# A change to a kernel

A Trainium2 kernel in raw Bass. Each change is traced through the code before it is run; then its result is given, and at the end why.

## The inputs

The reference program's inputs, by name, type and shape:

~~~text
L0_attn_Z_in: float32 [4, 256, 256]
L0_attn_A_l: float32 [32, 32]
L0_attn_r_l: float32 [1]
L0_attn_B_l: float32 [32, 32]
L0_attn_C_l: float32 [32, 32]
L0_ffn_rn_pre1: float32 [256]
L0_ffn_rn_pre2: float32 [256]
L0_ffn_rn_post1: float32 [256]
L0_ffn_rn_post2: float32 [256]
L0_ffn_rn_post: float32 [256]
L0_ffn_w_gate: float32 [256, 1024]
L0_ffn_w_up: float32 [256, 1024]
L0_ffn_w_down: float32 [1024, 256]
L0_ffn_router_w: float32 [256, 8]
L0_ffn_router_scale: float32 [256]
L0_ffn_per_expert_scale: float32 [8]
L0_ffn_we_gate: float32 [8, 256, 128]
L0_ffn_we_up: float32 [8, 256, 128]
L0_ffn_we_down: float32 [8, 128, 256]
L1_attn_w_dkv: float32 [128, 256]
L1_attn_w_q: float32 [256, 256]
L1_attn_w_uk: float32 [256, 128]
L1_attn_w_uv: float32 [256, 128]
L1_attn_w_o: float32 [256, 256]
L1_ffn_wg: float32 [256, 8]
L1_ffn_w1: float32 [8, 128, 256]
L1_ffn_w2: float32 [8, 256, 128]
~~~

## The kernel

This version passes the check below. Parts that the changes do not touch are left out, as marked.

~~~python
from collections import namedtuple
from contextlib import ExitStack
import concourse.bass as bass
from concourse import mybir
F32 = mybir.dt.float32
F32R = mybir.dt.float32r
U32 = mybir.dt.uint32
ALU = mybir.AluOpType
ACT = mybir.ActivationFunctionType
AX = mybir.AxisListType
P = 128
D = 256
# ... lines 13 to 15 left out
BLK = BT * P
KC = D // P
E = 8
J0 = 8
U0 = J0 + E
U1 = E
# ... lines 22 to 25 left out
HEADS = 16
HD = D // HEADS
SLOT = 32
SEQ = 256
LAG = 2
STAGES = ["ffn0", "attn0", "ffn0", "ffn1", "attn1", "ffn1"]
NORMS = [(0, 0), (0, 1), (1, 0), (2, 0), (1, 1), (2, 1), (3, 0), (3, 1), (4, 0), (4, 1), (5, 0), (5, 1)]
HOSTED = (1, 2)
BY_ACT = 7
WA = 2 * D + 2 * P + D + D + 2 * D
W_Q, W_C, W_K, W_V, W_O = 0, 2 * D, 3 * D, 4 * D, 5 * D
PAIRS = HEADS // 2
PAIR = 2 * HD
K_ROWS = 3 * PAIR
ONE_COL = K_ROWS + 4
GROUP = 4
TURN = 7
SUM = 14
OUT_STEPS = (28, 30, 33, 35, 37, 39)
V_STEPS = (25, 41)
# ... lines 46 to 59 stand in the diff
            return ctx.enter_context(nc.sbuf_tensor(name, shape, dt))
        def sem(name):
            return ctx.enter_context(nc.semaphore(name))
        ps = ctx.enter_context(nc.psum_tensor("ps", [P, 8, 512], F32))
        x = sb("x", [P, TILES, D])
        z2 = sb("z", [P, 2, BT, D])
        zh = sb("zh", [P, KC, BLK], F32R)
        zl = sb("zl", [P, KC, BLK], F32R)
        w1_h = sb("w1_h", [P, E, 2 * D], F32R)
        w1_l = sb("w1_l", [P, E, 2 * D], F32R)
        NST = 2
        stage = sb("stage", [P, NST, 3 * D])
        stage1 = stage
        wr_raw = sb("wr_raw", [P, 2, KC, E])
        wr_h = sb("wr_h", [P, 2, KC, P], F32R)
        wr_l = sb("wr_l", [P, 2, KC, P], F32R)
        pre_c = sb("pre_c", [P, 3, KC])
        post_b = sb("post_b", [P, 3 * D + E])
        ident = sb("ident", [P, P])
        cap_c = sb("cap_c", [P, 1])
        iota_b = sb("iota_b", [P, BT * E])
        gel = sb("gel", [P, 2, BLK])
        act32 = sb("act32", [P, 2, BLK])
        ah = sb("ah", [P, NA, BLK], F32R)
        al = sb("al", [P, NA, BLK], F32R)
# ... lines 85 to 98 left out
        small = sb("small", [SA, BLK])
# ... lines 100 to 115 left out
        a0 = sb("a0", [SA, 3 * SA])
        r0c = sb("r0c", [P, 1])
        m0 = sb("m0", [P, 2, P])
        pt = sb("pt", [SA, SA])
        mt = macc[:, :, :].rearrange("p (s c) d -> p s c d", c=2)
        att = comb[:, :, :].rearrange("p (s c) d -> p s c d", c=2)
        with ExitStack() as first:
            def sb0(name, shape, dt=F32R):
                return first.enter_context(nc.sbuf_tensor(name, shape, dt))
            w0u_h = sb0("w0u_h", [P, U0, KC, 2, P])
            w0u_l = sb0("w0u_l", [P, U0, KC, 2, P])
            w0d_h = sb0("w0d_h", [P, U0, D])
            w0d_l = sb0("w0d_l", [P, U0, D])
        wa_h = sb("wa_h", [P, WA], F32R)
        wa_l = sb("wa_l", [P, WA], F32R)
        bias = sb("bias", [P, 3 * P])
        ch = sb("ch", [P, BLK], F32R)
        cl = sb("cl", [P, BLK], F32R)
        qh = sb("qh", [P, 2, BLK], F32R)
        ql = sb("ql", [P, 2, BLK], F32R)
# ... lines 136 to 143 stand in the diff
        wa_raw = va[:, :, :, :].rearrange("p t h s -> p (t h s)")[:, 0:WA]
        rows_raw = pbt[:, :, :, :].rearrange("p g j q -> p (g j q)")[K_ROWS:P, 0:2 * SEQ]
        ot = [b[:, :, :].rearrange("p s (g q) -> p (s g) q", q=SEQ) for b in (gel, act32)]
# ... lines 147 to 152 stand in the diff
        x_in_s = [sem(f"x_loaded{b}") for b in range(3)]
        ident_s = sem("ident_loaded")
        pre_s = sem("pre_weights_loaded")
        const_s = sem("consts_loaded")
        stage_s = [sem(f"stage_loaded{i}") for i in range(NST)]
        out_s = sem("out_stored")
        x_half_s = sem("x_first_tiles_done")
        setup_pool = sem("setup_pool")
        wr_split = sem("router_split")
        w_hi = sem("weights_hi")
        w_lo = sem("weights_lo")
        bn_s = sem("ln_stats")
        mv_s = sem("ln_mean_var")
        zse_s = sem("ln_var_eps")
        zs_s = sem("ln_scale")
        mean_n_s = sem("ln_mean_negated")
        shift_z_s = sem("ln_shift")
        z_s = sem("z_ready")
        zt_s = sem("zt_ready")
        zh_s = sem("zh_ready")
# ... lines 173 to 193 left out
        rms_e_s = sem("rms_eps_added")
        rd_s = sem("dense_rms_ready")
        rm_s = sem("moe_rms_ready")
        rc_s = sem("sum_rms_ready")
        dn_s = sem("dense_normed")
        mn_s = sem("moe_normed")
        comb_s = sem("sum_ready")
        fin_s = sem("ffn_out_ready")
        x_s = [sem(f"x_done{b}") for b in range(2)]
        a0_set = sem("attn0_setup")
        pt_ps_s = sem("attn0_bc_in_psum")
        mt_ps_s = sem("attn0_mt_in_psum")
        px_ps_s = sem("attn0_px_in_psum")
        mt_s = sem("attn0_mt")
        px_s = sem("attn0_px")
        sc_ps_s = sem("attn0_scores_in_psum")
        att_s = sem("attn0_relu")
        attz_s = sem("attn0_corner")
        xz_s = sem("attn0_xz")
        o0_s = sem("attn0_out_in_psum")
# ... lines 214 to 225 stand in the diff
        wah_s = sem("attn1_weights_hi")
        wal_s = sem("attn1_weights_lo")
        q_ps = sem("q_in_psum")
        qh_s = sem("q_hi")
        ql_s = sem("q_lo")
        c_ps = sem("ckv_in_psum")
        ch_s = sem("ckv_hi")
        cl_s = sem("ckv_lo")
        k_ps = sem("k_in_psum")
        kh_s = sem("k_hi")
        kl_s = sem("k_lo")
        v_ps = sem("v_in_psum")
        v_s = sem("v_ready")
        s_ps = sem("scores_in_psum")
        sm_s = sem("scores_biased")
        shz_s = sem("shift_constants")
        shh_s = sem("shift_hi")
        shl_s = sem("shift_lo")
        sht_ps = sem("shift_t_in_psum")
        sht_s = sem("shift_t_ready")
        t_ps = sem("scores_t_in_psum")
# ... lines 247 to 259 left out
        plan, blocks = [], {"ffn0": 0, "ffn1": 0, "attn1": 0}
        chain = [(s, kind) for s, kind in enumerate(stages) if kind != "attn0"]
# ... lines 262 to 281 left out
        def units(st, b, kind):
            return {"ffn0": U0, "ffn1": U1}[kind] * ({"ffn0": st.d0, "ffn1": st.d1}[kind] + b * (st.kind == kind))
        def before(st, b):
            return st.kind if b else st.before
        attn1_p = [st.p for st in plan if st.kind == "attn1"][0]
        blocks_before_attn1 = [st.d1 for st in plan if st.kind == "attn1"][0] if "attn1" in stages else 0
        def prepare_at(st, b):
            return 5 if b == 0 else 4
        last_ffn0 = max(st.s for st in plan if st.kind == "ffn0")
# ... lines 291 to 302 left out
        def head(hd):
            return hd // 2 % SLOTS, hd % 2
        def pair_scores(gp):
            bank = ps[:, gp % 2, :]
            return bank[:, 0:SEQ], bank[:, SEQ:2 * SEQ], ps[:, MISC_BANK, 0:SEQ]
        def turned_bank(hd):
            return 3 + hd % 2
        def out_bank(n, t):
            return PV_BANK if t and n == 3 else OUT_BANK
        @block.sync
        def _(sp):
            def load_x(b):
                parts = 1 if b else 2
                for i in range(parts):
                    lo, hi = BT * b + BT * i // parts, BT * b + BT * (i + 1) // parts
                    sp.dma_start(x[:, lo:hi, :], x_in[P * lo:P * hi, :].rearrange("(t p) d -> p t d", p=P))\
                      .then_inc(x_in_s[2 * i + b], 16)
            def store(lo, hi):
                sp.dma_start(out[P * lo:P * hi, :].rearrange("(t p) d -> p t d", p=P), x[:, lo:hi, :]).then_inc(out_s, 16)
            def write(b, m, kind):
                hi, lo, hi_s, lo_s = ((qh, ql, qh_s, ql_s), (kh, kl, kh_s, kl_s))[kind]
                sp.wait_ge(hi_s, 2 * b + m + 1)
                sp.wait_ge(lo_s, 2 * b + m + 1)
                for i, src in enumerate((hi, lo)):
# ... lines 327 to 340 stand in the diff
                for part, hl in enumerate((0, 0, 1)):
# ... lines 342 to 348 stand in the diff
                    sp.wait_ge(w_lo, u - NST + 1)
                src, n = (w0[u], 3 * D) if u < U0 else (w1[u - U0], 2 * D)
                sp.dma_start(stage[:, u % NST, 0:n], src).then_inc(stage_s[u % NST], 16)
                if u == NST - 1:
                    load_x(1)
            if "attn1" in stages:
                for b in range(2):
                    sp.wait_ge(x_s[b], last_ffn0 + 1)
# ... lines 357 to 365 stand in the diff
                    read(h)
                for m, kind in ((0, 0), (0, 1), (1, 0), (1, 1)):
                    write(1, m, kind)
                for h in range(4, 8):
                    read(h)
            sp.wait_ge(x_s[0], len(stages))
            store(0, BT)
            sp.wait_ge(x_half_s, 1)
            store(BT, BT + 2)
            sp.wait_ge(x_s[1], len(stages))
            store(BT + 2, TILES)
            sp.wait_ge(out_s, 48)
        @block.gpsimd
        def _(pool):
# ... lines 380 to 385 stand in the diff
                if p >= norms:
                    return
                kind = stages[NORMS[p][0]]
                if kind == "ffn0":
                    mul, add = 1.0 + RMS_EPS, RMS_EPS * LN_EPS
                else:
                    mul, add = 1.0, LN_EPS
                pool.wait_ge(mv_s, p + 1)
                if p:
                    pool.wait_ge(zs_s, p)
                nc.gpsimd.tensor_scalar(zs_e[:, :], mv[:, :, 1], mul, add, ALU.mult, ALU.add).then_inc(zse_s, 1)
                pool.wait_ge(zse_s, p + 1)
                if p:
                    pool.wait_ge(z_s, p)
                if p >= BY_ACT:
                    nc.gpsimd.tensor_scalar(mean_n[:, :], mv[:, :, 0], -1.0, None, ALU.mult).then_inc(mean_n_s, 1)
                nc.gpsimd.tensor_tensor(zs[:, :], zs_e[:, :], half[:, :], ALU.pow).then_inc(zs_s, 1)
                if p >= BY_ACT:
                    pool.wait_ge(mean_n_s, p - BY_ACT + 1)
                    pool.wait_ge(zs_s, p + 1)
                    nc.gpsimd.tensor_tensor(shift_z[:, :], mean_n[:, :], zs[:, :], ALU.mult).then_inc(shift_z_s, 1)
            def rms(i, squares, ready, fb, mul, add):
                pool.wait_ge(squares, fb + 1)
                nc.gpsimd.tensor_scalar(ssq_e[:, i, :], ssq[:, i, :], mul, add, ALU.mult, ALU.add).then_inc(rms_e_s, 1)
                state["rms"] += 1
                pool.wait_ge(rms_e_s, state["rms"])
                nc.gpsimd.tensor_tensor(rinv[:, i, :], ssq_e[:, i, :], half[:, :], ALU.pow).then_inc(ready, 1)
            def moe_rms(fb):
                rms(1, msq_s, rm_s, fb, 1.0 / D, RMS_EPS)
            def sum_rms(fb):
                rms(2, csq_s, rc_s, fb, 4.0 / D, 4.0 * RMS_EPS)
            def hidden_lo(st, b):
                for c in range(U1):
                    n = U1 * (st.k + b) + c
                    slot = (U0 * f0 + n) % NA
                    pool.wait_ge(ah1_s, n + 1)
                    if n >= NA:
                        pool.wait_ge(down1_s, n - NA + 1)
                    nc.gpsimd.tensor_tensor(al[:, slot, :], act32[:, n % 2, :], ah[:, slot, :].bitcast(F32),
                                            ALU.subtract).then_inc(al1_s, 1)
                    if before(st, b) == "ffn0" and c == 1:
                        moe_rms(f0 - 1)
                    if before(st, b) == "ffn0" and c == 4:
                        sum_rms(f0 - 1)
                    if c == prepare_at(st, b):
                        ln_scale(norm(st, b) + 1)
                    if st.k + b == 1 and c >= U1 - WL and "attn1" in stages:
                        i = c - (U1 - WL)
                        cols = slice(i * WA // WL, (i + 1) * WA // WL)
                        if i == 0:
                            pool.wait_ge(wah_s, 1)
                        nc.gpsimd.tensor_tensor(wa_l[:, cols], wa_raw[:, cols], wa_h[:, cols].bitcast(F32),
                                                ALU.subtract).then_inc(wal_s, 1)
            def mask(hd):
                pool.wait_ge(exp_s, hd + 1)
# ... lines 441 to 453 stand in the diff
                    if st.kind == "ffn1":
                        hidden_lo(st, b)
                    elif st.kind == "ffn0":
                        fb = st.k + b
                        if fb:
                            moe_rms(fb - 1)
                            sum_rms(fb - 1)
                        ln_scale(fb * 2 if fb else 1)
                        rms(0, dsq_s, rd_s, fb, 1.0 / D, RMS_EPS)
                        if hosted(fb) is not None:
# ... lines 464 to 474 stand in the diff
                if st.kind == "ffn1" and st.k == 0 and "attn1" in stages:
                    pool.wait_ge(wal_s, WL)
                    nc.gpsimd.memset(va[:, :, :, :], 0.0).then_inc(wal_s, 1)
                    pool.wait_ge(wal_s, WL + 1)
                    nc.gpsimd.memset(va[:, :, :, HD:HD + 1], 1.0).then_inc(wal_s, 1)
                    nc.gpsimd.memset(shift[:, :, :, :], 0.0).then_inc(shz_s, 1)
                    pool.wait_ge(shz_s, 1)
                    nc.gpsimd.memset(shift[:, :, :, ONE_COL:ONE_COL + 1], 1.0).then_inc(shz_s, 1)
        @block.tensor
        def _(pe):
            def split3(o, lh, ll, rh, rl, start, stop, **kw):
                pe.matmul(o, lh, rh, start=start, stop=False, **kw)
                pe.matmul(o, ll, rh, start=False, stop=False, **kw)
                return pe.matmul(o, lh, rl, start=False, stop=stop, **kw)
            def transposes(p):
                pe.wait_ge(z_s, p + 1)
                if p == attn1_p + 1:
                    for done in (qh_s, ql_s):
                        pe.wait_ge(done, 2)
# ... lines 494 to 521 left out
            def block_start(st, b):
# ... lines 523 to 526 left out
                if before(st, b) != "attn1":
# ... lines 528 to 574 left out
            def down0(n):
# ... lines 576 to 580 left out
                if c == J0 and fb == 0 and "attn0" in stages:
                    pe.wait_ge(a0_set, 3)
                if c == J0:
                    pe.wait_ge(tk, TK * routed["ffn0", fb] + 1)
                    if hosted(fb) is not None:
                        pe.wait_ge(x_s[hosted(fb)], 2)
# ... lines 587 to 597 left out
            def ffn1(st):
                k = st.k
                for b in range(2):
                    for c in range(U1):
                        n, fb = U1 * (k + b) + c, k + b
                        last_out = before(st, b) == "attn1"
# ... lines 604 to 633 left out
            def down1(n):
                c, slot = n % U1, (U0 * f0 + n) % NA
# ... lines 636 to 638 left out
                if "attn1" in stages and n == U1 * 2:
                    pe.wait_ge(yt_s, 8)
                for t in range(BT):
                    mm = split3(ps[:, 6 - 2 * (n % 2) + t // 2, (t % 2) * D:(t % 2 + 1) * D],
                                ah[:, slot, t * P:(t + 1) * P], al[:, slot, t * P:(t + 1) * P],
                                w1_h[:, c, D:], w1_l[:, c, D:], True, True)
                mm.then_inc(down1_s, 1)
            def attn1(st):
# ... lines 647 to 654 left out
                pe.wait_ge(acc_s, E * f0 + U1 * st.d1 - 1)
# ... lines 656 to 665 left out
                for s in range(4 * HEADS + SUM):
                    if s < 4 * HEADS:
                        scores(s)
                    if TURN <= s < 4 * HEADS + TURN:
                        scores_t(s - TURN)
# ... lines 671 to 709 left out
                    pe.wait_ge(kl_s, 2)
                w = W_K + m * P
                split3(ps[:, k_bank(b, m), :], wa_h[:, w:w + P], wa_l[:, w:w + P], ch[:, :], cl[:, :], True, True)\
                    .then_inc(k_ps, 1)
            def project_v(n):
                if n == 1:
                    pe.wait_ge(qh_s, 1)
                    pe.wait_ge(ql_s, 1)
                elif n == 2:
                    pe.wait_ge(qh_s, 4)
                    pe.wait_ge(ql_s, 4)
                elif n == 3:
                    pe.wait_ge(yt_s, 2)
                for i in range(2):
                    t = 2 * (n % 2) + i
                    mm = split3(ps[:, v_bank(n), i * D:(i + 1) * D], ch[:, t * P:(t + 1) * P],
                                cl[:, t * P:(t + 1) * P], wa_h[:, W_V:W_V + D], wa_l[:, W_V:W_V + D], True, True)
                mm.then_inc(v_ps, 1)
            def scores(hd):
                gp, e = divmod(hd, 2)
# ... lines 730 to 737 stand in the diff
                    if gp >= 2:
                        pe.wait_ge(sm_s, 2 * gp - 3)
                    pe.matmul(both, qs[0:K_ROWS, slot, 0:P], k_both[:, :, 0:P], start=True, stop=True)
                elif gp:
                    pe.wait_ge(sm_s, 2 * gp)
                pe.matmul(second[e], qs[0:K_ROWS, slot, P:SEQ], k_both[:, e, :], start=True, stop=True).then_inc(s_ps, 1)
            def shift_turn(g):
                if g == 0:
                    pe.wait_ge(shz_s, 2)
                    pe.wait_ge(ch_s, 2)
                    pe.wait_ge(cl_s, 2)
                    pe.wait_ge(acc_s, E * f0 + U1 * blocks_before_attn1)
                pe.wait_ge(shl_s, g + 1)
                if g:
                    pe.wait_ge(sht_s, g)
                for i in range(4):
                    mm = pe.transpose(ps[:, 2, i * P:(i + 1) * P], shift[:, g % 2, i, :], ident[:, :])
                mm.then_inc(sht_ps, 1)
            def scores_t(hd):
# ... lines 757 to 763 stand in the diff
                    pe.wait_ge(kh_s, 4)
                    pe.wait_ge(kl_s, 4)
                pe.wait_ge(sht_s, hd // GROUP + 1)
                if hd >= 2:
                    pe.wait_ge(exp_s, hd - 1)
                pe.matmul(ps[:, bank, 0:P], ks[:, slot, e, P:SEQ], qs[:, slot, P:SEQ],
                          start=True, stop=True)
                pe.matmul(ps[:, bank, P:3 * P], ks[:, slot, e, 0:P], qs[:, slot, :],
                          start=True, stop=True).then_inc(t_ps, 1)
            def pv(g, c):
                n, gi = divmod(g, 4)
                if c == 0:
                    pe.wait_ge(cap_s, GROUP * (g + 1))
                    if gi == 0:
                        pe.wait_ge(v_s, n + 1)
                    if g:
                        pe.wait_ge(ot_s, g)
                for j in range(4):
                    o = ps[SLOT * j:SLOT * (j + 1), PV_BANK, g % 2 * SEQ + c * P:(g % 2 + 1) * SEQ]
                    mm = pe.matmul(o, va[:, 2 * (n % 2) + c, 4 * gi + j, :],
# ... lines 784 to 847 left out
            for st in plan:
                {"ffn0": ffn0, "ffn1": ffn1, "attn1": attn1}[st.kind](st)
# ... lines 850 to 852 left out
        def _(act):
            def weights_hi(u):
                act.wait_ge(stage_s[u % NST], 16 * (u // NST + 1))
                raw = stage[:, u % NST, :]
                if u < U0:
                    if u == 0:
                        act.wait_ge(pre_s, 16)
                    for kc in range(KC):
                        nc.scalar.activation(w0u_h[:, u, kc, :, :], raw[:, kc * D:(kc + 1) * D], ACT.Copy,
                                             scale=pre_c[:, int(u >= J0), kc:kc + 1])
                    nc.scalar.activation(w0d_h[:, u, :], raw[:, 2 * D:3 * D], ACT.Copy).then_inc(w_hi, 1)
                else:
                    nc.scalar.activation(w1_h[:, u - U0, :], raw[:, 0:2 * D], ACT.Copy).then_inc(w_hi, 1)
            def normalise(p):
# ... lines 867 to 869 left out
                for t in range(BT):
                    a = nc.scalar.activation(z2[:, b, t, :], x[:, BT * b + t, :], ACT.Identity, bias=shift_z[:, t:t + 1],
                                             scale=zs[:, t:t + 1])
                a.then_inc(z_s, 1)
            def z_hi(p):
                for kc in range(KC):
                    act.wait_ge(zt_s, KC * (zt_count(p) - 1) + kc + 1)
                    nc.scalar.activation(zh[:, kc, :], ps[:, kc, :], ACT.Copy).then_inc(zh_s, 1)
            def squares(i, src, wait, before, done):
# ... lines 879 to 881 left out
                for t in range(BT):
                    a = nc.scalar.activation(sq[:, t, :], src(t), ACT.Square, accum_out=ssq[:, i, t:t + 1])
                a.then_inc(done, 1)
            def logits_t_out(n, bank):
                act.wait_ge(lgt_ps_s, n + 1)
                nc.scalar.activation(lgt, ps[0:E, bank, :], ACT.Copy).then_inc(lgt_s, 1)
# ... lines 888 to 895 left out
            def act_hi(n):
# ... lines 897 to 899 left out
                nc.scalar.activation(ah[:, n % NA, :], act32[:, n % 2, :], ACT.Copy).then_inc(ah_s, 1)
# ... lines 901 to 907 left out
            def ffn0(st):
                p, k = st.p, st.k
                for b in range(2):
                    for c in range(U0):
# ... lines 912 to 927 left out
                        if fb == 3 and c < U1:
# ... lines 929 to 943 left out
            def ffn1(st):
                p, k = st.p, st.k
                for b in range(2):
                    for c in range(U1):
                        n, fb = U1 * (k + b) + c, k + b
                        if c == 0:
                            left_hi(st, b)
                            if before(st, b) != "attn1":
                                z_hi(p + b)
                            if before(st, b) == "attn1":
# ... lines 954 to 956 left out
                        act.wait_ge(h1_s, n + 1)
                        if n >= NA:
                            act.wait_ge(down1_s, n - NA + 1)
                        if n >= 2:
                            act.wait_ge(al1_s, n - 1)
                        elif n == 0 and f0:
                            act.wait_ge(al_s, U0 * f0)
                        if c == 0 and before(st, b) == "attn1":
                            act.wait_ge(ob_ps, 8)
                        nc.scalar.activation(act32[:, n % 2, :], ps[:, n % 3, :], ACT.Relu)
                        nc.scalar.activation(ah[:, (U0 * f0 + n) % NA, :], ps[:, n % 3, :], ACT.Relu).then_inc(ah1_s, 1)
                        if c == (1 if before(st, b) == "ffn0" else 2):
                            exps(routed["ffn1", fb])
                        if before(st, b) == "ffn0" and c == 1:
                            moe_squares(f0 - 1)
                        if before(st, b) == "ffn0" and c == 4:
                            sum_squares(f0 - 1)
                        if c == prepare_at(st, b) + 1 and p + b + 1 < norms:
                            normalise(p + b + 1)
# ... lines 976 to 987 stand in the diff
                    act.wait_ge(written_s[0][m], 32)
                nc.scalar.activation(qh[:, m, :], ps[:, q_bank(b, m), :], ACT.Copy, scale=-(HD ** -0.5)).then_inc(qh_s, 1)
            def c_hi(b):
                act.wait_ge(c_ps, b + 1)
                nc.scalar.activation(ch[:, :], ps[:, c_bank(b), :], ACT.Copy).then_inc(ch_s, 1)
            def k_hi(b, m):
                act.wait_ge(k_ps, 2 * b + m + 1)
                if b:
                    act.wait_ge(written_s[1][m], 32)
                nc.scalar.activation(kh[:, m, :], ps[:, k_bank(b, m), :], ACT.Copy).then_inc(kh_s, 1)
            def v_out(n):
                act.wait_ge(v_ps, n + 1)
                act.wait_ge(wal_s, WL + 2)
                if n >= 2:
                    act.wait_ge(pv_ps, 4 * (n - 1))
                t = 2 * (n % 2)
                nc.scalar.activation(va[:, t:t + 2, :, 0:HD], ps[:, v_bank(n), :].rearrange("p (t h d) -> p t h d", t=2, d=HD),
                                     ACT.Copy).then_inc(v_s, 1)
            def attn1(st):
                p = st.p
                z_hi(p)
                c_hi(0)
                q_hi(0, 0)
                q_hi(0, 1)
                k_hi(0, 0)
                k_hi(0, 1)
                normalise(p + 1)
                z_hi(p + 1)
                v_out(0)
                v_out(1)
# ... lines 1018 to 1029 stand in the diff
                            if s - HEADS * n == OUT_STEPS[3 * t + 1] + 1:
                                out_hi(n, t)
                    if s % GROUP == 1 and GROUP < s < 4 * HEADS + GROUP:
# ... lines 1033 to 1040 stand in the diff
                        out_t((s - SUM) // GROUP)
                    if s - 1 in V_STEPS:
                        v_out(2 + V_STEPS.index(s - 1))
                    if s == Z_STEP + 1 and st.after:
                        z_hi(p + 2)
# ... lines 1046 to 1059 stand in the diff
                if g >= SLOTS // 2:
                    act.wait_ge(t_ps, GROUP * (g - SLOTS // 2 + 1))
                nc.scalar.activation(qs[K_ROWS:P, slot:slot + 2, :],
                                     ps[K_ROWS:P, 2, :].rearrange("p (a q) -> p a q", a=2), ACT.Copy).then_inc(sht_s, 1)
            def probs(hd):
                act.wait_ge(t_ps, hd + 1)
                if hd >= 8:
                    act.wait_ge(pv_ps, hd // GROUP - 1)
                nc.scalar.activation(pbt[:, hd // GROUP % 2, hd % GROUP, :], ps[:, turned_bank(hd), 0:3 * P], ACT.Exp,
                                     scale=-1.0).then_inc(exp_s, 1)
            def out_t(g):
                act.wait_ge(pv_ps, g + 1)
                if g >= 8:
                    act.wait_ge(ob_ps, 2 * (g // 4 - 1))
                nc.scalar.activation(ot[g // 4 % 2][:, g % 4, :], ps[:, PV_BANK, g % 2 * SEQ:(g % 2 + 1) * SEQ], ACT.Copy).then_inc(ot_s, 1)
            def out_hi(n, t):
                act.wait_ge(o2_ps, 2 * n + t + 1)
                nc.scalar.activation(oth[n][:, t, :, :].rearrange("p c q -> p (c q)"), ps[:, out_bank(n, t), 0:D], ACT.Copy)\
                  .then_inc(oth_s, 1)
            def attn0_mt(a, i):
                act.wait_ge(mt_ps_s, 2 * a + i + 1)
                nc.scalar.activation(mt[:, i, :, :], ps[:, 7, :], ACT.Copy).then_inc(mt_s, 1)
# ... lines 1082 to 1084 left out
            act.dma_start(pre_c[:, :, :], pre).then_inc(pre_s, 16)
            act.dma_start(ident[:, :], ident_in).then_inc(ident_s, 16)
            act.dma_start(wr_raw[:, :, :, :], wr).then_inc(const_s, 16)
            act.dma_start(a0[:, :], att0).then_inc(const_s, 16)
            act.dma_start(r0c[:, :], r0.partition_broadcast(P)).then_inc(const_s, 16)
            act.dma_start(cap_c[:, :], cap_in).then_inc(const_s, 16)
            act.dma_start(iota_b[:, :], iota_in.partition_broadcast(P)).then_inc(const_s, 16)
            act.dma_start(post_b[:, :], posts.partition_broadcast(P)).then_inc(const_s, 16)
            if "ffn0" in stages:
                weights_hi(0)
            for st in plan:
                {"ffn0": ffn0, "ffn1": ffn1, "attn1": attn1}[st.kind](st)
        @block.vector
        def _(dve):
# ... lines 1099 to 1115 left out
            def router_weights():
                dve.wait_ge(const_s, 16 * N_SETUP)
                dve.wait_ge(pre_s, 16)
                dve.wait_ge(setup_pool, 3)
# ... lines 1120 to 1127 left out
            def ln_stats(p):
# ... lines 1129 to 1131 left out
                else:
                    dve.wait_ge(x_s[b], s)
# ... lines 1134 to 1144 left out
            def normalise(p):
                b = NORMS[p][1]
                dve.wait_ge(zs_s, p + 1)
                if p >= 2:
                    last = last_norm(p)
                    if stages[NORMS[last][0]] == "attn0":
# ... lines 1151 to 1170 left out
            def shift_logits(n, top):
# ... lines 1172 to 1176 left out
                V.tensor_tensor(lsh[:, :, :], lg[:, :, :], mx[:, :, 0:1].broadcast_to([P, BT, E]),
# ... lines 1178 to 1184 left out
                for r in range(top):
                    i = V.tensor_tensor(eq[:, :, :, r], iota_b[:, :].rearrange("p (t e) -> p t e", t=BT),
                                        mif[:, :, r:r + 1].broadcast_to([P, BT, E]), ALU.is_equal)
# ... lines 1188 to 1190 left out
            def expert_weights(n, kind, slot):
# ... lines 1192 to 1199 left out
                tstep(V.tensor_tensor(gs[:, :, :], em[:, :, :], erec[:, :].rearrange("p (t o) -> p t o", o=1)
                                      .broadcast_to([P, BT, E]), ALU.mult))
                tdone()
                if kind == "ffn0":
                    pes = post_b[:, 3 * D:3 * D + E].rearrange("p (o e) -> p o e", o=1).broadcast_to([P, BT, E])
                    tstep(V.tensor_tensor(aff[:, slot, :, :], gs[:, :, :], pes, ALU.mult))
                else:
# ... lines 1207 to 1211 left out
                    tstep(V.scalar_tensor_tensor(aff[:, slot, :, :], gs1[:, :, :], 0.5, selm[:, :, :], ALU.mult, ALU.mult))
                assert steps["tk"] == TK * (n + 1)
            def accumulate(sums, ready, count, total, e, base, slot, n_tk):
# ... lines 1215 to 1219 left out
                for t in range(BT):
                    o = ps[:, base + t // 2, (t % 2) * D:(t % 2 + 1) * D]
                    a = aff[:, slot, t, e:e + 1]
# ... lines 1223 to 1257 left out
            def moe_norm(fb):
                dve.wait_ge(rm_s, fb + 1)
                dve.wait_ge(dn_s, fb + 1)
                if fb:
                    dve.wait_ge(x_s[(fb - 1) % 2], x_count(fb - 1))
# ... lines 1263 to 1268 left out
            def finish0(fb, b):
# ... lines 1270 to 1277 left out
                V.tensor_tensor(xb, xb, tmp[:, :, :], ALU.add).then_inc(x_s[b], 1)
# ... lines 1279 to 1289 left out
            def prepare(p, part):
                if p < norms and not (part and p >= BY_ACT):
                    (normalise if part else ln_stats)(p)
            def ffn0(st):
                p, k = st.p, st.k
                for b in range(2):
                    for c in range(U0):
# ... lines 1297 to 1313 left out
                        if fb == 0 and c == 3 and "attn0" in stages:
                            attn0_setup()
                        if fb == 3 and c < U1:
# ... lines 1317 to 1358 left out
            def ffn1(st):
                p, k = st.p, st.k
                for b in range(2):
                    for c in range(U1):
                        n, fb = U1 * (k + b) + c, k + b
                        after_ffn0, after_attn1 = (before(st, b) == kind for kind in ("ffn0", "attn1"))
# ... lines 1365 to 1392 left out
                if st.after is None:
                    for i in (3, 2, 1):
                        acc1(U1 * (k + 2) - i)
            def stage_of(fb):
                return [st.s for st in plan if st.kind == "ffn1" and st.k == fb // 2 * 2][0]
            def acc1(n):
                fb, e = divmod(n, U1)
                b, base, total = fb % 2, 6 - 2 * (n % 2), E * f0 + n
                dve.wait_ge(down1_s, n + 1)
                if e == 0:
                    dve.wait_ge(tk, TK * (routed["ffn1", fb] + 1))
                    dve.wait_ge(x_s[b], stage_of(fb))
                if total:
                    dve.wait_ge(acc_s, total)
                for t in range(BT):
# ... lines 1408 to 1410 left out
                    if t == 1 and n == U1 * blocks["ffn1"] - 1:
                        i.then_inc(x_half_s, 1)
                i.then_inc(acc_s, 1)
                if e == E - 1:
                    dve.wait_ge(acc_s, total + 1)
                    V.memset(mark[:, :], 0.0).then_inc(x_s[b], 1)
            def q_lo(b, m):
# ... lines 1418 to 1420 left out
                V.scalar_tensor_tensor(ql[:, m, :], ps[:, q_bank(b, m), :], -(HD ** -0.5), qh[:, m, :].bitcast(F32),
# ... lines 1422 to 1431 left out
            def attn1(st):
# ... lines 1433 to 1474 left out
            def bias_min(hd):
                dve.wait_ge(s_ps, hd + 1)
                if hd == 0:
                    dve.wait_ge(sel_in_s, 32)
                both, *second = pair_scores(hd // 2)
                e, row = hd % 2, hd % GROUP // 2 * 2
                parts = [(second[e], slice(P, 3 * P), row + 1, e)]
                if e == 0:
                    parts = [(both[:, P * j:P * (j + 1)], slice(0, P), row, j) for j in range(2)] + parts
                for s, cols, c, j in parts:
                    i = V.tensor_tensor_reduce(s, s, bias[:, cols], 1.0, FAR, ALU.add, ALU.min,
                                               nmin[:, hd // GROUP % 2, c, j:j + 1])
                i.then_inc(sm_s, 1)
            def shifts(g):
                cols = shift[:, g % 2, :, :]
                return nmin[:, g % 2, :, :], cols[:, :, K_ROWS:K_ROWS + 2], cols[:, :, K_ROWS + 2:K_ROWS + 4]
# ... lines 1491 to 1502 left out
            def out_norm(n, t):
# ... lines 1504 to 1508 left out
                V.reciprocal(rec[:, t, :], o[:, :, HD]).then_inc(rec_s, 1)
                dve.wait_ge(rec_s, c)
                V.tensor_tensor(on[:, t, :].rearrange("p (h d) -> p h d", d=HD), o[:, :, 0:HD],
                                rec[:, t, :].rearrange("p (h o) -> p h o", o=1).broadcast_to([P, HEADS, HD]),
# ... lines 1513 to 1518 left out
            def out_add(p, n, t):
# ... lines 1520 to 1523 left out
                if t == 1 and n % 2:
                    dve.wait_ge(yt_s, c)
                    V.memset(mark[:, :], 0.0).then_inc(x_s[n // 2], 1)
# ... lines 1527 to 1545 left out
            def attn0_add(a, i):
# ... lines 1547 to 1549 left out
                V.tensor_tensor(xb, xb, ps[:, 6 + i, :].rearrange("p (t d) -> p t d", t=2), ALU.add)                 .then_inc(x_s[a] if i else upd_s, 1)
            prepare(0, 0)
            prepare(0, 1)
            for st in plan:
                if st.kind == "ffn0" and st.k == 0:
                    weights_lo(0)
                {"ffn0": ffn0, "ffn1": ffn1, "attn1": attn1}[st.kind](st)
def kernel(**inputs):
    import numpy as np
    import concourse.bacc as bacc
    from concourse.bass_utils import run_bass_kernel_spmd
    a = {k: np.asarray(v) for k, v in inputs.items()}
    f = {k[7:]: v for k, v in a.items() if k.startswith("L0_ffn_")}
    dense = [f[n].reshape(KC, P, J0, P) for n in ("w_gate", "w_up")]
    dense = np.stack(dense).transpose(3, 2, 1, 0, 4)
    moe = [f[n].reshape(E, KC, P, P) for n in ("we_gate", "we_up")]
    moe = np.stack(moe).transpose(1, 3, 2, 0, 4)
    down = np.concatenate([f["w_down"].reshape(J0, P, D), f["we_down"]])
    w0 = np.concatenate([np.concatenate([dense, moe]).reshape(U0, P, 2 * D), down], axis=2)
    w1u = a["L1_ffn_w1"].reshape(E, P, KC, P).transpose(0, 3, 2, 1).reshape(E, P, D)
    w1 = np.concatenate([w1u, a["L1_ffn_w2"].transpose(0, 2, 1)], axis=2)
    wr = np.stack([f["router_w"].reshape(KC, P, E), a["L1_ffn_wg"].reshape(KC, P, E)]).transpose(2, 0, 1, 3)
    pre = np.stack([f[n].reshape(KC, P) for n in ("rn_pre1", "rn_pre2", "router_scale")]).transpose(2, 0, 1)
    posts = np.concatenate([f["rn_post1"], f["rn_post2"], f["rn_post"], f["per_expert_scale"]])
    att0 = np.concatenate([a["L0_attn_A_l"].T, a["L0_attn_B_l"], a["L0_attn_C_l"]], axis=1)
    cap = np.full((P, 1), 3.4028235e38, np.float32)
    cap[P - 1] = 0.0
    t = {n: a["L1_attn_" + n].T for n in ("w_q", "w_dkv", "w_uk", "w_uv", "w_o")}
    chunks = {n: v.reshape(-1, P, v.shape[1]).transpose(1, 0, 2).reshape(P, -1) for n, v in t.items()}
    wa = np.concatenate([chunks[n] for n in ("w_q", "w_dkv", "w_uk", "w_uv", "w_o")], axis=1)
    rows = np.zeros((P - K_ROWS, 2, SEQ), np.float32)
# ... lines 1581 to 1587 stand in the diff
    arrays = {
# ... lines 1589 to 1595 stand in the diff
    args = [nc.dram_tensor(f"in_{k}_dram", v.shape, mybir.dt.from_np(v.dtype), kind="ExternalInput").ap()
            for k, v in arrays.items()]
    out = nc.dram_tensor("out_dram", (TOKENS, D), F32, kind="ExternalOutput").ap()
    split_out = nc.dram_tensor("split_out", (2, 2, 2, D, BLK), F32, kind="Internal").ap()
    program(nc, *args, split_out, out)
    got = run_bass_kernel_spmd(nc, [{f"in_{k}_dram": v for k, v in arrays.items()}], core_ids=[0])
    return got.results[0]["out_dram"].reshape(4, SEQ, D)
~~~

## The check

Each version is built for the chip and then run in the instruction-level simulator with its race detector on. The run must end, and the outputs must be finite and agree with the reference within bounds. A version can fail by a data race, a semaphore race, a deadlock, NaN or inf, wrong values, a read of memory that it has not written, or a refusal by the build. The simulator fills memory that was never written with NaN and refuses most reads of bytes that still belong to an earlier tile. The race detector takes semaphore waits and drains, with what follows from them, as order. Queue order serves between TensorE's matmuls and transposes, except in the row-tile case below; on another engine it does not order a compute instruction's write after an earlier compute instruction's read, whatever the distance. It also counts as data races, when nothing orders them, two engines on one PSUM bank and 32-partition quadrant, reads included; two matmuls from different row tiles of one tiling mode into one bank and quadrant; and two Pool instructions in which different Q7 cores both read or both write the same 16 partitions, the cores being counted from each operand's start partition. A wait on an engine's compute instruction covers its earlier compute instructions. Most reads of SBUF or PSUM bytes last written under another tensor's name are refused, padding included.

## Change 1, to the kernel above

~~~diff
--- before.py
+++ after.py
@@ -46,14 +46,14 @@
 LN_STEPS = (57, 61)
 Z_STEP = 66
 HALF = PAIRS // 2
-SLOTS = 8
-AHEAD = 6
+SLOTS = 16
 STACKED = 16 * 9
+HALVES = SLOTS // HALF
 Stage = namedtuple("Stage", "s kind p gap k before after d0 d1")
 FAR = 3.0e38
 NA = 3
 N_SETUP = 6
-def program(nc, x_in, w0, w1, wr, pre, posts, att0, r0, ident_in, cap_in, iota_in, wa, rows_in, zeros_in, bias_in, split_out, out,
+def program(nc, x_in, w0, w1, wr, pre, posts, att0, r0, ident_in, cap_in, iota_in, wa, rows_in, bias_in, split_out, out,
             stages=STAGES):
     with ExitStack() as ctx:
         def sb(name, shape, dt=F32):
@@ -136,8 +136,6 @@
         kh, kl = ah, al
         qs = sb("qs", [P, SLOTS, SEQ], F32R)
         ks = sb("ks", [P, SLOTS, 2, SEQ], F32R)
-        q_raw = sb("q_raw", [P, 2, HALF, SEQ])
-        k_raw = sb("k_raw", [P, 2, HALF, 2, SEQ])
         va = sb("va", [P, BT, HEADS, SLOT])
         pbt = sb("pbt", [P, 2, 4, 3 * P])
         shift = macc[:, :, :].rearrange("p t d -> p (t d)").rearrange("p (s c m) -> p s c m", s=2, c=4)
@@ -147,6 +145,7 @@
         on = comb[:, 0:2, :]
         oth, otl = [[t[:, i, :].rearrange("p (t c q) -> p t c q", t=2, c=KC) for t, i in ((a, 2), (a, 2), (a, 2), (q, 0))]
                     for a, q in ((ah, qh), (al, ql))]
+        pad = sb("pad", [P, 2 * SEQ], F32R)
         mark = sb("mark", [P, 1])
         nmin = sb("nmin", [P, 2, 4, 2])
         rec = sb("rec", [P, 2, HEADS])
@@ -214,12 +213,11 @@
         upd_s = sem("attn0_updated")
         wa_s = sem("attn1_weights_loaded")
         sel_in_s = sem("attn1_consts_loaded")
-        zero_s = sem("k_raw_zeroed")
+        zero_s = sem("k_stacks_zeroed")
         written_s = [[sem(f"{kind}_written{m}") for m in range(2)] for kind in "qk"]
-        stack_s = [sem(f"stacks_loaded{m}") for m in range(2)]
-        pair_s = sem("k_pair_ready")
-        q_pair_s = sem("q_pair_ready")
-        rows_s = sem("k_rows_ready")
+        rows_s = sem("k_rows_rounded")
+        pad_s = sem("k_rows_spread")
+        stack_s = [sem(f"stacks_loaded{i}") for i in range(HALVES)]
         zth_ps = sem("half_zt_ready")
         zhh_s = sem("half_zh_ready")
         zlh_s = sem("half_zl_ready")
@@ -327,14 +325,14 @@
                     sp.dma_start(split_out[kind, i, b, P * m:P * (m + 1), :], src[:, m, :].bitcast(F32))\
                       .then_inc(written_s[kind][m], 16)
             def read(h):
-                n, m, i = h // 2, h % 2, h % 2
+                n, m, i = h // 2, h % 2, h % HALVES
                 b, cols, rows = n // 2, slice(n % 2 * SEQ, (n % 2 + 1) * SEQ), slice(P * m, P * (m + 1))
-                if h >= 2:
-                    sp.wait_ge(pair_s, HALF * (h - 1))
-                    sp.wait_ge(q_pair_s, HALF * (h - 1))
+                slots = slice(HALF * i, HALF * (i + 1))
+                if h >= HALVES:
+                    sp.wait_ge(t_ps, 2 * HALF * (h - HALVES + 1))
                 sp.wait_ge(written_s[0][m], 32 * (b + 1))
                 for part, hl in enumerate((0, 1, 0)):
-                    sp.dma_start(q_raw[PAIR * part:PAIR * (part + 1), i, :, :],
+                    sp.dma_start(qs[PAIR * part:PAIR * (part + 1), slots, :].bitcast(F32),
                                  split_out[0, hl, b, rows, cols].rearrange("(a r) q -> r a q", r=PAIR))\
                       .then_inc(stack_s[i], 16)
                 sp.wait_ge(written_s[1][m], 32 * (b + 1))
@@ -342,7 +340,7 @@
                     src = split_out[1, hl, b, rows, cols].rearrange("(a e r) q -> e r a q", e=2, r=HD)
                     for e in range(2):
                         r = PAIR * part + HD * e
-                        sp.dma_start(k_raw[r:r + HD, i, :, e, :], src[e]).then_inc(stack_s[i], 16)
+                        sp.dma_start(ks[r:r + HD, slots, e, :].bitcast(F32), src[e]).then_inc(stack_s[i], 16)
             load_x(0)
             for u in range(U0 + U1):
                 if u >= NST:
@@ -357,9 +355,18 @@
                 sp.dma_start(wa_raw, wa).then_inc(wa_s, 16)
                 sp.dma_start(bias[:, :], bias_in).then_inc(sel_in_s, 16)
                 sp.dma_start(rows_raw, rows_in).then_inc(sel_in_s, 16)
-                sp.dma_start(k_raw[0:K_ROWS, :, :, :, :].rearrange("p i a e q -> p (i a e q)"),
-                             zeros_in.partition_broadcast(K_ROWS)).then_inc(zero_s, 16)
-                sp.wait_ge(zero_s, 16)
+                sp.wait_ge(setup_pool, 4)
+                for part in range(3):
+                    for e in range(2):
+                        r = PAIR * part + HD * (1 - e)
+                        sp.dma_start(ks[r:r + HD, :, e, :].bitcast(F32),
+                                     pad[0:HD, 0:SEQ].bitcast(F32).rearrange("p (o q) -> p o q", o=1)
+                                     .broadcast_to([HD, SLOTS, SEQ])).then_inc(zero_s, 16)
+                sp.wait_ge(rows_s, 1)
+                sp.dma_start(ks[K_ROWS:P, :, :, :].rearrange("p s e q -> p s (e q)").bitcast(F32),
+                             pad[K_ROWS:P, :].bitcast(F32).rearrange("p (o q) -> p o q", o=1)
+                             .broadcast_to([P - K_ROWS, SLOTS, 2 * SEQ])).then_inc(pad_s, 16)
+                sp.wait_ge(zero_s, 6 * 16)
                 for m, kind in ((0, 0), (1, 0), (0, 1), (1, 1)):
                     write(0, m, kind)
                 for h in range(4):
@@ -380,6 +387,7 @@
             nc.gpsimd.memset(half[:, :], -0.5).then_inc(setup_pool, 1)
             nc.gpsimd.memset(wr_h[:, :, :, :].bitcast(F32), 0.0).then_inc(setup_pool, 1)
             nc.gpsimd.memset(wr_l[:, :, :, :].bitcast(F32), 0.0).then_inc(setup_pool, 1)
+            nc.gpsimd.memset(pad[0:HD, :].bitcast(F32), 0.0).then_inc(setup_pool, 1)
             pool.wait_ge(setup_pool, 1)
             state = {"rms": 0}
             def ln_scale(p):
@@ -441,13 +449,6 @@
                 both = pbt[:, hd // 4 % 2, hd % 4, 0:2 * P].rearrange("p (c q) -> p c q", c=2)
                 nc.gpsimd.affine_select(both, both, pattern=[[0, 2], [1, P]], compare_op=ALU.is_ge, fill=0.0, base=0,
                                         channel_multiplier=-1).then_inc(cap_s, 1)
-            def round_pair(gp):
-                h, slot = gp // HALF, gp % SLOTS
-                if gp % HALF == 0:
-                    pool.wait_ge(stack_s[h % 2], STACKED * (h // 2 + 1))
-                if gp >= SLOTS:
-                    pool.wait_ge(t_ps, 2 * (gp - SLOTS) + 2)
-                nc.gpsimd.tensor_copy(ks[0:K_ROWS, slot, :, :], k_raw[0:K_ROWS, h % 2, gp % HALF, :, :]).then_inc(pair_s, 1)
             ln_scale(0)
             for st in plan:
                 for b in range(2):
@@ -464,11 +465,7 @@
                             ln_scale(fb * 2 + 1)
                     elif b == 0:
                         ln_scale(st.p + 1)
-                        for gp in range(AHEAD):
-                            round_pair(gp)
                         for hd in range(4 * HEADS):
-                            if hd % 2 == 0 and hd // 2 + AHEAD < 4 * PAIRS:
-                                round_pair(hd // 2 + AHEAD)
                             if hd == LN_STEPS[0] - TURN + 1:
                                 ln_scale(st.p + 2)
                             mask(hd)
@@ -730,8 +727,9 @@
                 slot, k_both = gp % SLOTS, ks[0:K_ROWS, gp % SLOTS, :, :]
                 both, *second = pair_scores(gp)
                 if e == 0:
-                    pe.wait_ge(pair_s, gp + 1)
-                    pe.wait_ge(q_pair_s, gp + 1)
+                    if gp % HALF == 0:
+                        h = gp // HALF
+                        pe.wait_ge(stack_s[h % HALVES], STACKED * (h // HALVES + 1))
                     if gp == 0:
                         for done in (kh_s, kl_s):
                             pe.wait_ge(done, 3)
@@ -757,7 +755,7 @@
                 slot, e = head(hd)
                 bank = turned_bank(hd)
                 if hd == 0:
-                    pe.wait_ge(rows_s, 2)
+                    pe.wait_ge(pad_s, 16)
                     pe.wait_ge(qh_s, 3)
                     pe.wait_ge(ql_s, 3)
                 if hd == 1:
@@ -976,12 +974,9 @@
                         if fb == 1 and c == 2 and "attn1" in stages:
                             act.wait_ge(wa_s, 16)
                             nc.scalar.activation(wa_h[:, :], wa_raw, ACT.Copy).then_inc(wah_s, 1)
-                        if fb == 1 and c in (4, 5) and "attn1" in stages:
+                        if fb == 1 and c == 4 and "attn1" in stages:
                             act.wait_ge(sel_in_s, 32)
-                            slots = slice((c - 4) * SLOTS // 2, (c - 3) * SLOTS // 2)
-                            nc.scalar.activation(ks[K_ROWS:P, slots, :, :].rearrange("p s e q -> p s (e q)"),
-                                                 rows_raw.rearrange("p (o q) -> p o q", o=1)
-                                                 .broadcast_to([P - K_ROWS, SLOTS // 2, 2 * SEQ]), ACT.Copy).then_inc(rows_s, 1)
+                            nc.scalar.activation(pad[K_ROWS:P, :], rows_raw, ACT.Copy).then_inc(rows_s, 1)
             def q_hi(b, m):
                 act.wait_ge(q_ps, 2 * b + m + 1)
                 if b:
@@ -1018,12 +1013,8 @@
                 c_hi(1)
                 q_hi(1, 0)
                 k_hi(1, 0)
-                for gp in range(2):
-                    round_q(gp)
                 q_hi(1, 1)
                 k_hi(1, 1)
-                for gp in range(2, AHEAD):
-                    round_q(gp)
                 for s in range(4 * HEADS + SUM):
                     for n in range(3):
                         for t in range(2):
@@ -1033,8 +1024,6 @@
                         shift_out(s // GROUP - 1)
                     if TURN <= s < 4 * HEADS + TURN:
                         probs(s - TURN)
-                        if s % 2 == 0 and (s - TURN) // 2 + AHEAD < 4 * PAIRS:
-                            round_q((s - TURN) // 2 + AHEAD)
                     if s == LN_STEPS[1]:
                         normalise(p + 2)
                     if s > SUM and (s - SUM) % GROUP == 1:
@@ -1046,14 +1035,6 @@
                 if st.after != "ffn1":
                     out_hi(3, 0)
                     out_hi(3, 1)
-            def round_q(gp):
-                h, slot = gp // HALF, gp % SLOTS
-                if gp % HALF == 0:
-                    act.wait_ge(stack_s[h % 2], STACKED * (h // 2 + 1))
-                if gp >= SLOTS:
-                    act.wait_ge(t_ps, 2 * (gp - SLOTS) + 2)
-                nc.scalar.activation(qs[0:K_ROWS, slot, :], q_raw[0:K_ROWS, h % 2, gp % HALF, :], ACT.Copy)\
-                  .then_inc(q_pair_s, 1)
             def shift_out(g):
                 slot, _ = head(GROUP * g)
                 act.wait_ge(sht_ps, g + 1)
@@ -1581,7 +1562,6 @@
     for e in range(2):
         rows[e, e] = rows[2 + e, e] = -1.0
     rows[ONE_COL - K_ROWS] = -0.0625 * np.arange(SEQ)
-    zeros = np.zeros(PAIRS * BLK, np.float32)
     q, j = np.arange(SEQ)[:, None], np.arange(SEQ)[None, :]
     far = np.where(j <= q, -0.0625 * j, FAR).astype(np.float32)
     bias = np.concatenate([far[:P, :P], far[P:, :]], axis=1)
@@ -1589,7 +1569,7 @@
         "x": a["L0_attn_Z_in"].reshape(TOKENS, D), "w0": w0, "w1": w1, "wr": wr, "pre": pre, "posts": posts,
         "att0": att0, "r0": a["L0_attn_r_l"], "ident": np.eye(P, dtype=np.float32), "cap": cap,
         "iota": np.tile(np.arange(E, dtype=np.float32), BT), "wa": wa,
-        "rows": rows.reshape(P - K_ROWS, 2 * SEQ), "zeros": zeros, "bias": bias,
+        "rows": rows.reshape(P - K_ROWS, 2 * SEQ), "bias": bias,
     }
     arrays = {k: np.ascontiguousarray(v) for k, v in arrays.items()}
     nc = bacc.Bacc("TRN2", target_bir_lowering=False, num_devices=1)
~~~

### Trace

1. The diff in order.
- Constants: `SLOTS` 8→16, `AHEAD` removed, `HALVES = 16 // 4 = 4`, and the input `zeros_in` removed.
- Buffers: `q_raw` and `k_raw` removed; `qs` and `ks` double through `SLOTS`; new `pad` of `[P, 512]` F32R stands after `pbt` and before `mark`.
- Semaphores: `pair_s` and `q_pair_s` removed, `pad_s` added, `stack_s` now four, `rows_s` reused.
- `read(h)`: DMAs go straight into `qs` and `ks`, gated by `t_ps`.
- SP setup: six zero fills from `pad[0:HD, 0:SEQ]` into `ks`, one constant-row spread from `pad[K_ROWS:P, :]`.
- Pool: a fourth setup memset, `pad[0:HD, :]`; `round_pair` gone.
- PE: `scores` waits on `stack_s`, `scores_t` on `pad_s`.
- ACT: one copy into `pad[K_ROWS:P, :]`; `round_q` gone.
- Host: `zeros` removed.

2. Stack counts. `read(h)` issues 3 Q DMAs and 3·2 K DMAs, so 9·16 = 144 = `STACKED`. For h=0 the index is 0 and PE waits 144; for h=3 it is index 3 at 144; for h=4 it is index 0 at 288; for h=7 it is index 3 at 288. Could h=4 increments meet the 144 wait? SP first waits `t_ps` ≥ 2·4·(4-4+1) = 8, which needs heads 0 to 7 turned, after `scores(0)` passed its wait. No mixing.

3. Slot reuse. h=4 writes slots 0..3, used by pairs 0..3, heads 0..7. `t_ps` 8 covers the turned matmuls and the earlier `scores` on PE, since the Trainium skill's TensorE page says matmuls complete in program order. For h=7 the wait is 32, heads 24..31, slots 12..15. `shift_out(g)` at g=8 waits `t_ps` ≥ 4·(8-8+1) = 4, heads 0..3, pairs 0 and 1, whose slots 0 and 1 it rewrites. At g=15 it waits 32, also matched.

4. Rows within a slot. `PAIR` = 32 and `HD` = 16. Data for e goes to rows 32·part+16·e; zeros go to 32·part+16·(1-e). The six fills cover rows 0..95 once, complementary to the data. `zero_s` reaches 96 and SP waits 96. PE's `stack_s` wait follows DMAs issued by SP after its own `zero_s` wait, so the fills are ordered.

5. Constant rows. ACT writes `pad[96:128, :]` in `ffn1` and raises `rows_s`; SP waits 1 and spreads it to all 16 slots; PE waits `pad_s` 16 at head 0. All 512 columns of 32 partitions are written by ACT after the last ffn0 stage. This path closes.

6. Where does `pad` lie? It is written at kernel start but allocated after `first` closes, so it shares addresses with the w0 weights if it begins inside their span. Bytes per partition in `first`: `w0u_h` 16·2·2·128·4 = 32768, `w0u_l` 32768, `w0d_h` 16·256·4 = 16384, `w0d_l` 16384. The total is 98304, with `w0d_l` at 81920..98304.

7. The tensors that reuse that base, all printed:
- `wa_h`, `wa_l`: `WA` = 512+256+256+256+512 = 1792, so 7168 each, 14336.
- `bias` 384·4 = 1536, giving 15872.
- `ch`, `cl` 2048 each (a block fills a 512-word bank), giving 19968.
- `qh`, `ql` 4096 each, giving 28160.
- `qs` 16·256·4 = 16384, giving 44544.
- `ks` 16·2·256·4 = 32768, giving 77312.
- `va` 4·16·32·4 = 8192, giving 85504.
- `pbt` 2·4·384·4 = 12288, giving 97792.
`kh`, `kl`, `shift`, `on`, `oth`, `otl` are views. So `pad` holds 97792..99840. Its first 512 bytes, columns 0..127, are the last 512 bytes of `w0d_l`, namely `w0d_l[:, 15, 128:256]`.

8. Who writes those bytes last? Pool zeroes `pad[0:16, :]` at the head of its stream, before `ln_scale(0)`. DVE runs `prepare(0, 1)`, whose `normalise(0)` waits `zs_s` ≥ 1, raised by Pool after that memset. By the check's rule this wait covers the memset. `weights_lo(15)` comes later on DVE, so the order is fixed: zero first, then the weight remainder. The body of `weights_lo` is left out, but the PE down product needs `w0d_l` for unit 15 across all D columns, and SP's staging loop waits on `w_lo` for it.

9. Is `pad[0:HD, 0:128]` rewritten before its read? The only later write to `pad` is ACT's `pad[K_ROWS:P, :]`, partitions 96..127. SP waits `x_s[b]` ≥ `last_ffn0 + 1`, then `setup_pool` ≥ 4, already met long before, and reads `pad[0:HD, 0:SEQ]`, bytes 97792..98816 of partitions 0..15. Bytes 97792..98304 were last written under the name `w0d_l`. The check refuses such a read. If it were let through, low-order weight values would land in the zero rows of `ks` and disturb the scores.

10. Was this harmless before? The old sum is 28160 + 8192 + 16384 + 8192 + 16384 + 8192 + 12288 = 97792, and `mark` began there. `mark` and the buffers behind it, `nmin` and `rec`, are first written after the last `ffn0`, so the overlap had no effect. The old zeros came from DRAM by `zeros_in`, with no early SBUF source.

11. Remaining places. The buffers allocated after the scoped block grow by 2048 bytes in sum: `qs`+`ks` gain 24576, the raw stacks release 24576, `pad` adds 2048. The whole total cannot be formed, since allocations are left out, so a build refusal stays possible. DMA of F32 bits into F32R tensors carries values that `qh`, `ql`, `kh`, `kl` already hold rounded; the Trainium skill does not say that a builder refuses this. Access patterns step partitions only in dim 0, and the repeated source has a unit-contiguous last dim.

12. Weighing: slot reuse, stack counts and row coverage hold. The fault met on every schedule is SP's first zero fill, reading 512 bytes per partition that `w0d_l` wrote over `pad`. It precedes any wrong score. A space refusal is a lesser possibility. The forecast is a refused read of another tensor's bytes.

Verdict before the run: it reads memory that it has not written, or goes out of bounds (chance of passing: 6 in 100).

### Result

The version read memory that it had not written, or went out of bounds.

~~~text
RuntimeError: Attempt to read data for sbuf tensor pad (id: 73) accessed memory that's potentially conflicting with
  - w0d_l (line 124, 
~~~

## Trying a fix

Step 9, on the layout of steps 6 to 8, found this fault: the message's `pad` is read by the zero fills of `ks`, and its conflicting `w0d_l` wrote bytes 97792..98304 after the early memset. The message is cut after "line 124". The zeroing must follow the last `ffn0`.

~~~diff
--- before.py
+++ after.py
@@ -388,5 +388,4 @@
             nc.gpsimd.memset(wr_h[:, :, :, :].bitcast(F32), 0.0).then_inc(setup_pool, 1)
             nc.gpsimd.memset(wr_l[:, :, :, :].bitcast(F32), 0.0).then_inc(setup_pool, 1)
-            nc.gpsimd.memset(pad[0:HD, :].bitcast(F32), 0.0).then_inc(setup_pool, 1)
             pool.wait_ge(setup_pool, 1)
             state = {"rms": 0}
@@ -472,4 +471,5 @@
                 if st.kind == "ffn1" and st.k == 0 and "attn1" in stages:
                     pool.wait_ge(wal_s, WL)
+                    nc.gpsimd.memset(pad[0:HD, :].bitcast(F32), 0.0).then_inc(setup_pool, 1)
                     nc.gpsimd.memset(va[:, :, :, :], 0.0).then_inc(wal_s, 1)
                     pool.wait_ge(wal_s, WL + 1)
~~~

Pool now zeroes `pad` after its `wah_s` wait, which follows `wa_s` and SP's `x_s` waits, so the weights are dead. `setup_pool` still ends at 4. SP blocks longer, but has already issued the loads that Pool and ACT need in `ffn1`, so no cycle appears. Space is unchanged. What remains is a second fault that the refused read hid, such as a race among the direct stack loads or wrong values. Chance of passing: 82 in 100.

The patched version passed the check.

The pass confirms that zeroing `pad` after the last `ffn0` suffices; nothing ran on a chip. This is a cure: the direct fills of `ks` stay. The patch gives up overlap: SP's six fills and its constant-row spread now wait until Pool has finished `hidden_lo` for both blocks of the first `ffn1`, though the spot after `pool.wait_ge(wah_s, 1)` would already be ordered. The zeroing has to follow the last `ffn0` only while `pad` shares bytes with the weights. Allocating `pad` before the scoped block opens would also remove the fault (not run), if the 2048 bytes fit beside the weights, which the left-out allocations decide.

## Why change 1 failed

The check's own rule decides: most reads of bytes last written under another tensor's name are refused, this DMA's read of `pad` among them. A semaphore that counts an early write says nothing about a later write to the same bytes. Before the change, the zeros came from DRAM through `zeros_in`, after SP's `x_s` waits, so no SBUF source had to survive layer 0.

A chip would be harmed too (not run): by the code and the offsets of step 7, weight remainders in 128 of 256 columns would be copied into the `ks` rows meant to be zero, adding false terms to scores.

The trace in hindsight. Steps 6 to 9 decided it. Step 8 rests on the left-out body of `weights_lo`, and step 6 supposes that addresses are reused from the same base. The message bears out that `pad` shares bytes with `w0d_l` and that the read meets them; the count of 512 bytes rests on the sum in step 7. Step 11 left the total space open: the failing version was built and run, and the patched version keeps `pad` with the same shape and place, so the space suffices. The slot reuse, stack counts and row coverage of steps 2 to 5 stand unchanged in the patched version.

To carry over. When a new buffer is allocated after a scoped block closes and is initialised at kernel start, add up its byte offset. If any of its bytes fall inside the closed block, the write whose values are read later must come after the last use of the tensors that held those bytes, or the buffer must be placed clear of them.
